# A change to a kernel

A Trainium2 kernel in Tile. Each change is traced through the code before it is run; then its result is given, and at the end why.

## The inputs

The reference program's inputs, by name, type and shape:

~~~text
L0_attn_x: float32 [4, 2048, 256]
L0_attn_weight_qkv: float32 [256, 768]
L0_attn_out_w: float32 [256, 256]
L0_attn_out_b: float32 [256]
L0_ffn_W_r: float32 [256, 256]
L0_ffn_W_k: float32 [256, 256]
L0_ffn_W_v: float32 [256, 256]
L0_ffn_mu_r: float32 [256]
L0_ffn_mu_k: float32 [256]
~~~

## The kernel

This version passes the check below.

~~~python
import concourse.bass as bass
import concourse.tile as tile
from concourse import mybir
from concourse.masks import make_identity
F32 = mybir.dt.float32
F32R = mybir.dt.float32r
F16 = mybir.dt.float16
I32 = mybir.dt.int32
AF = mybir.ActivationFunctionType
ALU = mybir.AluOpType
AX = mybir.AxisListType
B, N, D = 4, 2048, 256
P = 128
CH = 512
NCH = N // CH
QB = 256
NBLK = N // QB
NG = B * NBLK
KT = N // P
EPS = 1e-5
PSC = 32768.0
XA = 8
XB = 7
def build(tc, x, wqT, wkT, wvT, owT, out_b, w_rT, w_kT, w_vT, mu_r, mu_k, out):
    nc = tc.nc
    cp = tc.alloc_tile_pool(name="cp", bufs=1)
    pool = tc.alloc_tile_pool(name="mp", bufs=1)
    ps_s = tc.alloc_tile_pool(name="ps_s", bufs=2, space=bass.MemoryType.PSUM)
    ps_z = tc.alloc_tile_pool(name="ps_z", bufs=1, space=bass.MemoryType.PSUM)
    ps_m = tc.alloc_tile_pool(name="ps_m", bufs=2, space=bass.MemoryType.PSUM)
    def new(shape, dt, tag, name, bufs):
        return pool.tile(shape, dt, tag=tag, name=name, bufs=bufs)
    def new_m(name, shape=(P, 2, QB)):
        return ps_m.tile(list(shape), F32, tag="m", name=name)
    ident = cp.tile([P, P], F32, name="ident")
    nhalf = cp.tile([P, P], F32, name="nhalf")
    bias_bc = cp.tile([P, D], F32, name="bias_bc")
    mu_rs = cp.tile([P, 2], F32, name="mu_rs")
    mu_ks = cp.tile([P, 2], F32, name="mu_ks")
    GH = cp.tile([P, 2, D], F16, name="GH")
    GL = cp.tile([P, 2, D], F16, name="GL")
    esc = cp.tile([P, 1], F32, name="esc")
    nesc = cp.tile([P, 1], F32, name="nesc")
    ones = cp.tile([1, P], F32, name="ones")
    sm = cp.tile([P, 8], F32, name="sm")
    def pair_r(name):
        return cp.tile([P, 2, D], F32R, name=name + "H"), cp.tile([P, 2, D], F32R, name=name + "L")
    Wvo, Wr, Wk, Wv = (pair_r(n) for n in ("Wvo", "Wr", "Wk", "Wv"))
    def mm_group(out_ap, pairs):
        for i, (l, r) in enumerate(pairs):
            nc.tensor.matmul(out_ap, l, r, start=(i == 0), stop=(i == len(pairs) - 1))
    def three(a, b):
        return ((a[0], b[0]), (a[0], b[1]), (a[1], b[0]))
    X, XT, TT, PTs, DEN, Z, CARRY, AS, E = {}, {}, {}, {}, {}, {}, {}, {}, {}
    def rows(t, g, n):
        b, q = divmod(g, N // n)
        return t[b, q * n:(q + 1) * n, :].rearrange("(j p) d -> p j d", p=P)
    def stats(src, name):
        n = src.shape[1]
        st = new([P, n, 6], F32, f"st{n}", "st" + name, 2)
        mv = new([P, n, 2], F32, f"mv{n}", "mv" + name, 6)
        for j in range(n):
            nc.vector.bn_stats(st[:, j, :], src[:, j, :])
        for j in range(n):
            nc.vector.bn_aggr(mv[:, j, :], st[:, j, :])
        ve = new([P, 2, n], F32, f"ve{n}", "ve" + name, 6)
        nc.vector.tensor_scalar(ve[:, 0, :], mv[:, :, 1], EPS, None, ALU.add)
        nc.vector.tensor_scalar(ve[:, 1, :], mv[:, :, 0], -1.0, None, ALU.mult)
        rs = new([P, n], F32, f"rs{n}", "rs" + name, 6)
        nc.gpsimd.tensor_tensor(rs, ve[:, 0, :], nhalf[:, 0:n], ALU.pow)
        nm = new([P, n], F32, f"nm{n}", "nm" + name, 6)
        nc.gpsimd.tensor_tensor(nm, ve[:, 1, :], rs, ALU.mult)
        return nm, rs
    def eng(e):
        return {"dve": nc.vector, "pool": nc.gpsimd}[e]
    def norm(e, dst, src, nm, rs, j):
        if e == "act":
            nc.scalar.activation(dst, src, AF.Identity, bias=nm[:, j:j + 1], scale=rs[:, j:j + 1])
        else:
            eng(e).tensor_scalar(dst, src, rs[:, j:j + 1], nm[:, j:j + 1], ALU.mult, ALU.add)
    def half(T, g, tag):
        if g % 2 == 0:
            T[g // 2] = new([P, 4, 3, P], F16, tag, f"{tag}{g // 2}", 8)
        return T[g // 2][:, 2 * (g % 2):2 * (g % 2) + 2]
    def a_load(g):
        AS[g] = {"x": new([P, 2, D], F32, "xa", f"xa{g}", XA)}
        nc.sync.dma_start(out=AS[g]["x"], in_=rows(x, g, QB))
    def a_stats(g):
        AS[g]["st"] = stats(AS[g]["x"], f"a{g}")
    def a_norm(g, e1="pool", e2="pool"):
        S = AS[g]
        nm, rs = S["st"]
        S["X"] = half(X, g, "X")
        for j in range(2):
            norm(e1, S["X"][:, j, 0:2, :].rearrange("p a d -> p (a d)"), S["x"][:, j, :], nm, rs, j)
        for j in range(2):
            xh = S["x"][:, j, P:D]
            norm(e2, xh, xh, nm, rs, j)
    def a_split(g, e="dve"):
        Xh = AS[g]["X"]
        eng(e).tensor_tensor(Xh[:, :, 2, :], AS[g]["x"][:, :, P:D], Xh[:, :, 1, :], ALU.subtract)
    def a_tr(g):
        nc.sync.dma_start_transpose(out=half(XT, g, "XT").rearrange("p j a t -> p (j a) t"),
                                    in_=AS.pop(g)["X"].rearrange("p j a d -> p (j a d)"))
    def t_mm(g):
        js = slice(2 * (g % 2), 2 * (g % 2) + 2)
        xl, xhH, xhL = (XT[g // 2][:, js, a, :] for a in range(3))
        ps = new_m(f"tps{g}")
        for m in range(2):
            ms = slice(m * P, (m + 1) * P)
            mm_group(ps[:, m, :], [(GH[:, 0, ms], xl), (GL[:, 0, ms], xl), (GH[:, 1, ms], xhH),
                                   (GL[:, 1, ms], xhH), (GH[:, 1, ms], xhL)])
        TT[g] = ps
    def t_hi(g):
        tH = new([P, 2, QB], F16, "tH", f"tH{g}", 2)
        nc.scalar.copy(tH, TT[g])
        TT[g] = (TT[g], tH)
    def t_lo(g):
        ps, tH = TT[g]
        tL = new([P, 2, QB], F16, "tL", f"tL{g}", 2)
        nc.vector.tensor_tensor(tL, ps, tH, ALU.subtract)
        TT[g] = (tH, tL)
    def s_mm(g, i, h, s):
        tH, tL = TT[g]
        qs = slice(i * P, (i + 1) * P)
        for k in range(2):
            xl, xhH, xhL = (XT[(g // NBLK) * NCH + 2 * h + k][:, :, a, :] for a in range(3))
            mm_group(s[:, k, :], [(tH[:, 0, qs], xl), (tL[:, 0, qs], xl), (tH[:, 1, qs], xhH),
                                  (tL[:, 1, qs], xhH), (tH[:, 1, qs], xhL)])
    def pv(g, kts, cs=(0, 1)):
        if g not in Z:
            Z[g] = ps_z.tile([P, 2, 512], F32, tag="z", name=f"z{g}")
        z, PT = Z[g], PTs[g]
        for kt in kts:
            xl, xhH, xhL = (X[(g // NBLK) * NCH + kt // 4][:, kt % 4, a, :] for a in range(3))
            pH, pL = PT[:, kt // 8, kt % 8, :], PT[:, kt // 8, 8 + kt % 8, :]
            for c in cs:
                prs = ((xhH, pH), (xhH, pL), (xhL, pH)) if c else ((xl, pH), (xl, pL))
                for n, (a, p) in enumerate(prs):
                    nc.tensor.matmul(z[:, c, 0:QB], a, p, start=(kt == 0 and n == 0),
                                     stop=(kt == KT - 1 and n == len(prs) - 1))
    def hl_pair(name):
        return new([P, 2, QB], F32R, "H", "H" + name, 5), new([P, 2, QB], F32R, "L", "L" + name, 5)
    def tok_mm(ps, A, W):
        for j in range(2):
            ts = slice(j * P, (j + 1) * P)
            mm_group(ps[:, j, :], [(a[:, c, ts], w[:, c, :]) for c in range(2) for a, w in three(A, W)])
    class Block:
        def __init__(self, g):
            self.g = g
            self.q = g % NBLK
        def t(self, tag, bufs=2, dt=F32):
            return new([P, 2, QB], dt, tag, f"{tag}{self.g}_", bufs)
        def load(self):
            self.x = self.t("x", XB)
            nc.sync.dma_start(out=self.x, in_=rows(x, self.g, QB))
        def zout(self, cs=slice(0, 2)):
            if cs.start == 0:
                self.z = hl_pair(f"z{self.g}")
            (H, L), z = self.z, Z[self.g][:, cs, 0:QB]
            nc.scalar.copy(H[:, cs, :], z)
            nc.vector.tensor_tensor(L[:, cs, :], z, H[:, cs, :].bitcast(F32), ALU.subtract)
        def proj(self):
            self.ps = new_m(f"op{self.g}")
            tok_mm(self.ps, self.z, Wvo)
        def y_ln2(self):
            g = self.g
            dn = DEN[g]
            ds = new([P, 2], F32, "ds", f"ds{g}", 2)
            nc.vector.tensor_tensor(ds, dn[:, :, 0], dn[:, :, 1], ALU.add)
            nc.vector.tensor_scalar(ds, ds, PSC, None, ALU.mult)
            rd = new([P, 2], F32, "rd", f"rd{g}", 2)
            nc.vector.reciprocal(rd, ds)
            self.y = self.t("y")
            for j in range(2):
                nc.vector.scalar_tensor_tensor(self.y[:, j, :], self.ps[:, j, :], rd[:, j:j + 1], bias_bc,
                                               ALU.mult, ALU.add)
            self.st = stats(self.y, f"b{g}")
        def x1(self, ns=("act", "act"), e="pool"):
            nm, rs = self.st
            for j in range(2):
                norm(ns[j], self.y[:, j, :], self.y[:, j, :], nm, rs, j)
            eng(e).tensor_tensor(self.x, self.x, self.y, ALU.add)
        def ln3(self):
            self.st = stats(self.x, f"c{self.g}")
        def h_norm(self, ns=("act", "act")):
            nm, rs = self.st
            self.h = self.t("h")
            for j in range(2):
                norm(ns[j], self.h[:, j, :], self.x[:, j, :], nm, rs, j)
        def h_tr(self):
            self.ps = new_m(f"ht{self.g}")
            for c in range(2):
                for j in range(2):
                    nc.tensor.transpose(self.ps[:, c, j * P:(j + 1) * P], self.h[:, j, c * P:(c + 1) * P], ident)
        def h_out(self, e="pool"):
            g = self.g
            self.hT = hT = new([P, 2, QB + 1], F32, "hT", f"hT{g}", 2)
            if self.q == 0:
                nc.gpsimd.memset(hT[:, :, 0:1], 0.0)
            else:
                nc.gpsimd.tensor_copy(hT[:, :, 0:1], E[g - 1].hT[:, :, QB:QB + 1])
            nc.scalar.copy(hT[:, :, 1:QB + 1], self.ps)
            self.dd = self.t("dd", 1)
            eng(e).tensor_tensor(self.dd, hT[:, :, 1:QB + 1], hT[:, :, 0:QB], ALU.subtract)
        def mix(self, nm, mu):
            m = self.t("m" + nm, 1)
            for c in range(2):
                nc.vector.scalar_tensor_tensor(m[:, c, :], self.dd[:, c, :], mu[:, c:c + 1],
                                               self.hT[:, c, 0:QB], ALU.mult, ALU.add)
            return m
        def k_mix(self):
            self.k = self.split("k", self.mix("k", mu_ks), "dve")
        def r_mix(self):
            self.r = self.split("r", self.mix("r", mu_rs), "pool")
        def mixes(self):
            self.mk, self.mr = self.mix("k", mu_ks), self.mix("r", mu_rs)
        def split(self, nm, m, e="pool"):
            H, L = hl_pair(f"{nm}{self.g}")
            nc.scalar.copy(H, m)
            eng(e).tensor_tensor(L, m, H.bitcast(F32), ALU.subtract)
            return H, L
        def splits(self):
            self.k, self.r = self.split("k", self.mk), self.split("r", self.mr)
        def k_mm(self):
            self.ps = new_m(f"k{self.g}")
            for m in range(2):
                ms = slice(m * P, (m + 1) * P)
                mm_group(self.ps[:, m, :], [(w[:, c, ms], a[:, c, :]) for c in range(2) for w, a in three(Wk, self.k)])
        def k_act(self):
            self.ka = ka = self.t("ka", 1)
            self.kas = hl_pair(f"ka{self.g}")
            nc.scalar.activation(ka, self.ps, AF.Relu)
            nc.vector.scalar_tensor_tensor(ka, self.ps, 0.0, ka, ALU.max, ALU.mult)
            nc.scalar.copy(self.kas[0], ka)
        def k_lo(self):
            H, L = self.kas
            nc.vector.tensor_tensor(L, self.ka, H.bitcast(F32), ALU.subtract)
        def r_mm(self):
            self.ps = new_m(f"r{self.g}")
            tok_mm(self.ps, self.r, Wr)
        def r_act(self):
            self.th = self.t("th", 1)
            nc.scalar.activation(self.th, self.ps, AF.Tanh, scale=0.5)
        def o_mm(self):
            self.ps = new_m(f"o{self.g}")
            tok_mm(self.ps, self.kas, Wv)
        def y4(self):
            self.y = self.t("y4")
            nc.vector.scalar_tensor_tensor(self.y, self.th, 1.0, self.ps, ALU.add, ALU.mult)
        def ln4(self):
            self.st = stats(self.y, f"d{self.g}")
        def fin(self, **kw):
            self.x1(**kw)
        def store(self):
            nc.sync.dma_start(out=rows(out, self.g, QB), in_=self.x)
    srcs = {"wq": wqT, "wk": wkT, "wv": wvT, "ow": owT, "w_k": w_kT, "w_r": w_rT, "w_v": w_vT}
    tags = {"wq": ("mk", 1), "wk": ("mr", 1), "wv": ("h", 2), "ow": ("y", 2), "w_k": ("ka", 1), "w_r": ("th", 1),
            "w_v": ("y4", 2), "w16": ("x", XB), "wvo": ("dd", 1)}
    W = {}
    def scratch(k):
        tag, bufs = tags[k]
        W[k] = new([P, 2, D], F32, tag, "scr_" + k, bufs)
    def w_load(eng_q, *ks):
        for k in ks:
            scratch(k)
            eng_q.dma_start(out=W[k], in_=srcs[k].rearrange("(c p) d -> p c d", p=P))
    def low(k, n, copy):
        w16 = W["w16"].rearrange("p c d -> p (c d)").bitcast(F16).rearrange("p (a c d) -> p a c d", a=4, c=2)[:, n]
        copy(w16, W[k][:, :, 0:P])
        copy(W[k][:, :, 0:P], w16)
    def outer(ps, a, b):
        for c in range(2):
            mm_group(ps[:, c, :], [(a[:, e, c * P:(c + 1) * P], b[:, e, :]) for e in range(2)])
    def split_w(src, pair):
        nc.scalar.copy(pair[0], src)
        nc.vector.tensor_tensor(pair[1], src, pair[0].bitcast(F32), ALU.subtract)
    def g_scale(gps):
        gm, gb, p2, rp = (sm[:, i:i + 1] for i in range(4))
        gmx = sm[0:1, 4:5]
        nc.vector.tensor_reduce(gm, gps, AX.XY, ALU.max, apply_absolute_value=True)
        mt = new_m("mt", (1, P))
        nc.tensor.transpose(mt, gm, ident)
        yield
        nc.vector.tensor_reduce(gmx, mt, AX.X, ALU.max)
        gbp = new_m("gbp", (P, 1))
        nc.tensor.matmul(gbp, ones, gmx, start=True, stop=True)
        yield
        nc.vector.tensor_scalar(gb, gbp, 2.0 ** -100, None, ALU.max)
        nc.vector.tensor_scalar(p2.bitcast(I32), gb.bitcast(I32), 0x7F800000, None, ALU.bitwise_and)
        nc.vector.reciprocal(rp, p2)
        nc.vector.tensor_scalar(rp, rp, 64.0, None, ALU.mult)
        nc.scalar.activation(GH, gps, AF.Copy, scale=rp)
        yield
        nc.vector.scalar_tensor_tensor(GL, gps, rp, GH, ALU.mult, ALU.subtract)
        nc.vector.tensor_scalar(esc, p2, 1.0 / 1024.0, None, ALU.mult)
        nc.vector.tensor_scalar(nesc, p2, -1.0 / 1024.0, None, ALU.mult)
        yield
    def head():
        nc.gpsimd.memset(nhalf, -0.5)
        nc.scalar.activation(ones, nhalf[0:1, :], AF.Copy, scale=-2.0)
        make_identity(nc, ident)
        scratch("w16")
        w_load(nc.sync, "wq")
        w_load(nc.scalar, "wk")
        for g in range(NBLK):
            a_load(g)
        low("wq", 0, nc.scalar.copy)
        low("wk", 1, nc.scalar.copy)
        gps = new_m("gps")
        outer(gps, W["wq"], W["wk"])
        gs = g_scale(gps)
        def n1(g):
            a_norm(g, "act", "pool" if g in POOLED else "dve")
        def n2(g):
            a_split(g, "pool" if g in POOLED else "dve")
            a_tr(g)
        POOLED = (2, 4, 6)
        a_stats(0)
        a_stats(1)
        n1(0)
        a_stats(2)
        n2(0)
        n1(1)
        next(gs)
        n2(1)
        a_stats(3)
        n1(2)
        n2(2)
        next(gs)
        a_stats(4)
        n1(3)
        next(gs)
        n2(3)
        a_stats(5)
        n1(4)
        next(gs)
        t_mm(0)
        n2(4)
        a_stats(6)
        n1(5)
        t_hi(0)
        n2(5)
        a_stats(7)
        t_lo(0)
        n1(6)
        n2(6)
        n1(7)
        n2(7)
        w_load(nc.sync, "wv", "ow", "w_k", "w_r", "w_v")
        nc.sync.dma_start(out=bias_bc, in_=out_b.partition_broadcast(P))
        nc.sync.dma_start(out=mu_ks, in_=mu_k.rearrange("(c p) -> p c", p=P))
        nc.sync.dma_start(out=mu_rs, in_=mu_r.rearrange("(c p) -> p c", p=P))
        low("wv", 2, nc.scalar.copy)
        a_load(NBLK)
    def rest_1():
        scratch("wvo")
        nc.scalar.copy(W["wvo"], W["vps"])
        split_w(W["wvo"], Wvo)
    def rest_2():
        split_w(W["w_k"], Wk)
        split_w(W["w_r"], Wr)
    def rest_3():
        nc.vector.tensor_scalar(W["w_v"], W["w_v"], 0.5, None, ALU.mult)
        split_w(W["w_v"], Wv)
    def hooks(it, i):
        e0, e1, e2, e3 = (E.get(it - d) for d in (2, 3, 4, 5))
        w1, pa, ms, w3, pb, end = [], [], [], [], [], []
        def on(e, lst, *names):
            if e is not None:
                lst += [getattr(e, n) for n in names]
        if i == 0:
            on(e0, w1, "zout")
            on(e3, w1, "y4")
            on(e1, w1, "h_norm")
            on(e0, pa, "proj")
            on(e1, pa, "h_tr")
            on(e1, ms, "h_out")
            on(e0, w3, "y_ln2")
            on(e3, w3, "ln4")
            on(e2, pb, "k_mm")
        else:
            on(e2, w1, "k_act")
            on(e0, w1, "x1")
            on(e3, w1, "fin")
            on(e2, pa, "r_mm")
            on(e2, ms, "r_act")
            on(e2, w3, "k_lo")
            on(e1, w3, "mixes")
            on(e0, w3, "ln3")
            on(e2, pb, "o_mm")
            on(e1, end, "splits")
            on(e3, end, "store")
            on(E.get(it), end, "load")
            if 1 <= it < NG - 1:
                pa.insert(0, lambda: t_mm(it + 1))
                ms.insert(0, lambda: t_hi(it + 1))
                w3.insert(0, lambda: t_lo(it + 1))
        if it == 1:
            pb.append(rest_2 if i else rest_1)
        elif it == 2 and i == 0:
            pb.append(rest_3)
        b, q = divmod(it, NBLK)
        s = 2 * q + i
        for j in range(NBLK):
            g = (b + 1) * NBLK + j
            s0 = 2 * j if j < NBLK - 1 else 2 * j - 1
            for gg, s1 in ((g, s0 + (g == NBLK)), (g + NBLK, s0 + 2 * NBLK)):
                if NBLK <= gg < NG:
                    k = s - s1
                    if k == -1:
                        end.append(lambda g=gg: a_load(g))
                    elif k == 0:
                        w3.append(lambda g=gg: a_stats(g))
                    elif k == 1:
                        w1.append(lambda g=gg: a_norm(g))
                        w3.append(lambda g=gg: a_split(g))
                        end.append(lambda g=gg: a_tr(g))
        return w1, pa, ms, w3, pb, end
    def run(fs):
        for f in fs:
            f()
    class Scores:
        def __init__(self, g, i):
            self.g, self.i, self.n = g, i, f"{g}_{i}"
            if i == 0:
                E[g] = Block(g)
                PTs[g] = new([P, 2, KT, QB], F16, "PT", f"PT{g}", 2)
                DEN[g] = new([P, 2, 2], F32, "den", f"den{g}", 3)
            self.mx = new([P, 2], F32, "mx", f"mx{self.n}", 3)
            self.s, self.p, self.hl = [None] * 2, [None] * 2, [None] * 2
        def mm(self, h, pl=ps_s, tag="s"):
            self.s[h] = pl.tile([P, 2, 512], F32, tag=tag, name=f"s{self.n}_{h}")
            s_mm(self.g, self.i, h, self.s[h])
        def max(self, h):
            nc.vector.tensor_reduce(self.mx[:, h:h + 1], self.s[h], AX.XY, ALU.max)
        def bias(self):
            self.bb = new([P, 1], F32, "bb", f"bb{self.n}", 3)
            nc.vector.tensor_scalar(self.bb, self.mx[:, 0:1], self.mx[:, 1:2], nesc, ALU.max, ALU.mult)
        def exp(self, h):
            self.p[h] = new([P, 1024], F32, "p", f"p{self.n}_{h}", 3)
            nc.scalar.activation(self.p[h], self.s[h].rearrange("p a q -> p (a q)"), AF.Exp, bias=self.bb, scale=esc,
                                 accum_out=DEN[self.g][:, self.i, h:h + 1])
        def hi(self, h):
            self.hl[h] = new([P, 2, 1024], F16, "hl", f"hl{self.n}_{h}", 3)
            nc.scalar.activation(self.hl[h][:, 0, :], self.p[h], AF.Copy, scale=PSC)
        def lo(self, h):
            hl = self.hl[h]
            nc.vector.scalar_tensor_tensor(hl[:, 1, :], self.p[h], PSC, hl[:, 0, :], ALU.mult, ALU.subtract)
            nc.sync.dma_start_transpose(out=PTs[self.g][:, h, :, self.i * P:(self.i + 1) * P],
                                        in_=hl.rearrange("p a k -> p (a k)"))
    def first():
        s0, s1 = Scores(0, 0), Scores(0, 1)
        h0, h1 = hooks(0, 0), hooks(0, 1)
        s0.mm(0)
        s0.mm(1)
        t_mm(1)
        s1.mm(0, ps_z, "z")
        W["vps"] = new_m("vps")
        outer(W["vps"], W["wv"], W["ow"])
        s1.mm(1)
        s0.max(0)
        s0.max(1)
        s0.bias()
        s1.max(0)
        for h in range(2):
            s0.exp(h)
            s0.hi(h)
        t_hi(1)
        s0.lo(0)
        s1.max(1)
        s1.bias()
        s0.lo(1)
        t_lo(1)
        for h in range(2):
            s1.exp(h)
            s1.hi(h)
            s1.lo(h)
        for fs in h0 + h1:
            run(fs)
    def step(it, i):
        w1, pa, ms, w3, pb, end = hooks(it, i)
        last = (it, i) == (NG - 1, 1)
        run(w1)
        if it < NG:
            sc = Scores(it, i)
            for h in range(2):
                sc.mm(h)
                sc.max(h)
            sc.bias()
            for h in range(2):
                sc.exp(h)
                if last:
                    sc.hi(h)
                    sc.lo(h)
        run(pa)
        if 1 <= it <= NG:
            pv(it - 1, range(8 * i, 8 * i + 8))
        run(ms)
        run(w3)
        run(pb)
        if not last:
            for h in range(2):
                sc.hi(h)
                sc.lo(h)
        run(end)
    def tail():
        e27, e28, e29, e30, e31 = (E[g] for g in range(NG - 5, NG))
        mid, lo, hi = ("dve", "act"), slice(0, 1), slice(1, 2)
        g = NG - 1
        e30.zout()
        e30.proj()
        e30.y_ln2()
        e29.h_norm()
        e29.h_tr()
        e29.h_out()
        e28.k_mm()
        e28.k_act()
        e28.r_mm()
        e28.r_act()
        e28.k_lo()
        e27.y4()
        e30.x1(e="dve")
        e30.ln3()
        e27.ln4()
        pv(g, range(KT), (0,))
        e29.mixes()
        e29.splits()
        e28.o_mm()
        e27.fin()
        e27.store()
        e31.zout(lo)
        e30.h_norm(mid)
        e30.h_tr()
        pv(g, range(KT), (1,))
        e28.y4()
        e30.h_out("dve")
        e28.ln4()
        e30.k_mix()
        e30.r_mix()
        e28.fin()
        e28.store()
        e31.zout(hi)
        e31.proj()
        e31.y_ln2()
        e29.k_mm()
        e29.k_act()
        e29.r_mm()
        e29.r_act()
        e31.x1(mid, "dve")
        e31.ln3()
        e29.k_lo()
        e29.o_mm()
        e30.k_mm()
        e31.h_norm(mid)
        e31.h_tr()
        e30.k_act()
        e31.h_out("dve")
        e31.k_mix()
        e30.r_mm()
        e30.r_act()
        e30.k_lo()
        e31.r_mix()
        e31.k_mm()
        e30.o_mm()
        e29.y4()
        e31.k_act()
        e31.k_lo()
        e29.ln4()
        e31.r_mm()
        e31.r_act()
        e31.o_mm()
        e30.y4()
        e29.fin()
        e29.store()
        e30.ln4()
        e31.y4()
        e31.ln4()
        e30.fin(ns=mid)
        e30.store()
        e31.fin(ns=mid, e="dve")
        e31.store()
    with tc.manual_schedule():
        head()
        first()
        for it in range(1, NG):
            for i in range(2):
                step(it, i)
        tail()
    for pl in (ps_m, ps_z, ps_s, pool, cp):
        pl.release()
def kernel(**inputs):
    import numpy as np
    import concourse.bacc as _bacc
    from concourse.bass_utils import run_bass_kernel_spmd as _run
    a = {k[3:]: np.asarray(v) for k, v in inputs.items()}
    S = D // 4
    def roll(v, ax):
        return np.roll(v, S, axis=ax)
    def cc(v):
        return np.ascontiguousarray(v)
    wT = roll(a["attn_weight_qkv"].T, 1)
    arrays = {
        "x": cc(roll(a["attn_x"], 2)),
        "wqT": cc(wT[0:D]), "wkT": cc(wT[D:2 * D]), "wvT": cc(wT[2 * D:3 * D]),
        "owT": cc(roll(a["attn_out_w"].T, 1)),
        "out_b": cc(roll(a["attn_out_b"], 0)),
        "w_rT": cc(roll(roll(a["ffn_W_r"].T, 0), 1)),
        "w_kT": cc(roll(roll(a["ffn_W_k"].T, 0), 1)),
        "w_vT": cc(roll(roll(a["ffn_W_v"].T, 0), 1)),
        "mu_r": cc(roll(a["ffn_mu_r"], 0)),
        "mu_k": cc(roll(a["ffn_mu_k"], 0)),
    }
    nc = _bacc.Bacc("TRN2", target_bir_lowering=False, num_devices=1)
    ins = {}
    feed = {}
    for k, v in arrays.items():
        ins[k] = nc.dram_tensor(f"in_{k}_dram", v.shape, mybir.dt.from_np(v.dtype), kind="ExternalInput").ap()
        feed[f"in_{k}_dram"] = v
    out = nc.dram_tensor("out_0_dram", (B, N, D), F32, kind="ExternalOutput").ap()
    with tile.TileContext(nc) as tc:
        build(tc, out=out, **ins)
    r = _run(nc, [feed], core_ids=[0])
    return np.ascontiguousarray(np.roll(r.results[0]["out_0_dram"], -S, axis=2))
~~~

## The check

Each version is built for the chip and then run in the instruction-level simulator with its race detector on. The run must end, and the outputs must be finite and agree with the reference within bounds. A version can fail by a data race, a semaphore race, a deadlock, NaN or inf, wrong values, a read of memory that it has not written, or a refusal by the build. The simulator fills memory that was never written with NaN and refuses most reads of bytes that still belong to an earlier tile. Tile gives a tile its slot at its first write; tiles of one tag take their slots in the order in which the code first writes them, while other ready work may be reordered; a deadlock over slots is found when the kernel is built.

## Change 1, to the kernel above

~~~diff
--- before.py
+++ after.py
@@ -140,7 +140,7 @@
                     nc.tensor.matmul(z[:, c, 0:QB], a, p, start=(kt == 0 and n == 0),
                                      stop=(kt == KT - 1 and n == len(prs) - 1))
     def hl_pair(name):
-        return new([P, 2, QB], F32R, "H", "H" + name, 5), new([P, 2, QB], F32R, "L", "L" + name, 5)
+        return new([P, 2, QB], F32R, "H", "H" + name, 6), new([P, 2, QB], F32R, "L", "L" + name, 6)
     def tok_mm(ps, A, W):
         for j in range(2):
             ts = slice(j * P, (j + 1) * P)
@@ -438,7 +438,7 @@
             self.bb = new([P, 1], F32, "bb", f"bb{self.n}", 3)
             nc.vector.tensor_scalar(self.bb, self.mx[:, 0:1], self.mx[:, 1:2], nesc, ALU.max, ALU.mult)
         def exp(self, h):
-            self.p[h] = new([P, 1024], F32, "p", f"p{self.n}_{h}", 3)
+            self.p[h] = new([P, 1024], F32, "p", f"p{self.n}_{h}", 2)
             nc.scalar.activation(self.p[h], self.s[h].rearrange("p a q -> p (a q)"), AF.Exp, bias=self.bb, scale=esc,
                                  accum_out=DEN[self.g][:, self.i, h:h + 1])
         def hi(self, h):
@@ -509,68 +509,68 @@
         mid, lo, hi = ("dve", "act"), slice(0, 1), slice(1, 2)
         g = NG - 1
         e30.zout()
+        pv(g, range(KT), (0,))
         e30.proj()
         e30.y_ln2()
-        e29.h_norm()
+        e29.h_norm(mid)
         e29.h_tr()
-        e29.h_out()
+        e29.h_out("dve")
         e28.k_mm()
+        e27.y4()
+        e31.zout(lo)
         e28.k_act()
+        pv(g, range(KT), (1,))
+        e30.x1(mid, "dve")
+        e30.ln3()
+        e28.k_lo()
+        e27.ln4()
+        e29.k_mix()
         e28.r_mm()
         e28.r_act()
-        e28.k_lo()
-        e27.y4()
-        e30.x1(e="dve")
-        e30.ln3()
-        e27.ln4()
-        pv(g, range(KT), (0,))
-        e29.mixes()
-        e29.splits()
         e28.o_mm()
-        e27.fin()
-        e27.store()
-        e31.zout(lo)
-        e30.h_norm(mid)
-        e30.h_tr()
-        pv(g, range(KT), (1,))
-        e28.y4()
-        e30.h_out("dve")
-        e28.ln4()
-        e30.k_mix()
-        e30.r_mix()
-        e28.fin()
-        e28.store()
         e31.zout(hi)
         e31.proj()
         e31.y_ln2()
+        e27.fin()
+        e27.store()
+        e29.r_mix()
+        e30.h_norm(mid)
+        e30.h_tr()
+        e30.h_out("dve")
         e29.k_mm()
         e29.k_act()
+        e31.x1(mid, "dve")
+        e31.ln3()
+        e28.y4()
+        e28.ln4()
+        e30.k_mix()
+        e29.k_lo()
         e29.r_mm()
         e29.r_act()
-        e31.x1(mid, "dve")
-        e31.ln3()
-        e29.k_lo()
+        e31.h_norm(mid)
         e29.o_mm()
+        e30.r_mix()
         e30.k_mm()
-        e31.h_norm(mid)
+        e30.k_act()
         e31.h_tr()
-        e30.k_act()
         e31.h_out("dve")
+        e28.fin()
+        e28.store()
         e31.k_mix()
+        e30.k_lo()
         e30.r_mm()
+        e29.y4()
         e30.r_act()
-        e30.k_lo()
         e31.r_mix()
+        e30.o_mm()
         e31.k_mm()
-        e30.o_mm()
-        e29.y4()
         e31.k_act()
         e31.k_lo()
-        e29.ln4()
         e31.r_mm()
+        e30.y4()
         e31.r_act()
         e31.o_mm()
-        e30.y4()
+        e29.ln4()
         e29.fin()
         e29.store()
         e30.ln4()
~~~

### Trace

1. The hunks.
   - `hl_pair`: tags "H" and "L" go from 5 to 6 slots, each [128, 2, 256] F32R.
   - `exp`: tag "p" goes from 3 to 2 slots, each [128, 1024] F32.
   - `tail`: the calls are reordered. `e29.mixes`/`e29.splits` become `k_mix` and `r_mix`. `e29.h_norm` and `e30.x1` now take `mid`. `e29.h_out` takes "dve". Tags touched include "m" and "z" (PSUM) and H, L, h, hT, dd, mk, mr, ka, th, y, y4 and the statistics tags.

2. Space. An H or L slot is 2·256·4 = 2048 bytes per partition, so two tags gain 4096 bytes. A p slot is 1024·4 = 4096 bytes, and one is removed. The sum is unchanged to the byte. The scratch table `tags` names neither "H", "L" nor "p", so slot sizes there do not shift.

3. Tag "p" with two slots. Question: can a third p tile be first written while two still have readers later in the code?
   - In `first`: `s0.exp(0)`, `s0.hi(0)`, `s0.exp(1)`, `s0.hi(1)`, then `s0.lo(0)` and `s0.lo(1)`, and only then `s1.exp(0)`. Both p tiles have had their last read, in `lo`, by that point.
   - A middle step: `exp(0)` and `exp(1)` fill both slots, the end of the step runs `hi`, `lo` for h = 0, 1, and the next step's `exp` follows.
   - In step (31, 1), each `exp` is followed at once by its `hi` and `lo`. At most two are live, and every slot wait points backwards in the code.

4. State entering `tail`. Step (31, 0) ran `proj`/`y_ln2` for block 29, `h_tr`/`h_out` for 28, `k_mm` for 27. Step (31, 1) ran `k_act`, `r_mm`, `o_mm` for 27, `x1`/`ln3` for 29, `mixes`/`splits` for 28, and `fin`/`store` for 26. So o27 holds one "m" slot, k28 and r28 hold H/L slots, and block 29's `st` is from `ln3`.

5. Tag "z", one slot. `e30.zout()` reads all of Z[30], then `pv(g, range(KT), (0,))` first writes Z[31]. The slot wait is on copies earlier in the code that need no later matmul. `proj` of 30 now queues on PE behind `pv`, and that `pv` needs only X and PT31, whose transposes were issued in step (31, 1).
   - Z is [P, 2, 512] F32, one 2 KiB bank per c. `e31.zout(lo)` reads bank c = 0 after the c = 0 group; `pv(..., (1,))` writes the other bank. The Trainium skill's PSUM page puts collisions at bank × quadrant, so these two may overlap. Each c group starts with its own `start` in its own bank, so no bits are cleared under the other. `zout(hi)` follows the second `pv`.

6. Tag "m", two slots. Question: o27 is unread until `e27.y4()`, yet op30, ht29 and k28 are allocated first; does that block?
   - op30 takes the free slot and `y_ln2` frees it; ht29 takes it and `e29.h_out` frees it; k28 takes it. `e27.y4()` then frees o27's slot, and `k_act` frees k28's. Slots come from a free pool, so the held one does not have to be next in turn.
   - r28 is freed by `r_act`; o28 stays. op31, ht30, k29 use the other slot, each freed by `y_ln2`, `h_out`, `k_act` before the next. `e28.y4()` frees o28.
   - r29 freed by `r_act`; o29 stays; k30 and ht31 pass through the other slot. r30 joins o29: two live. `e29.y4()` frees o29, `e30.r_act()` frees r30.
   - o30 and k31: two live; `e31.k_act` frees k31; r31 joins o30; `e30.y4` and `e31.r_act` free both before or around o31. No allocation finds two tiles whose readers come later.

7. `self.ps` is overwritten by each matmul method. For each block, every reader follows its own writer before the next: 29 goes ht, `h_out`, k, `k_act`, r, `r_act`, o, `y4`; 30 and 31 go op, `y_ln2` and then the same chain. No `y4` picks up a different product.

8. Tag "th", one slot. `e28.r_act` follows `e27.y4`; `e29.r_act` follows `e28.y4`; `e29.y4()` was placed between `e30.r_mm` and `e30.r_act`; `e30.y4()` precedes `e31.r_act`. Each new write follows the last read of the old tile.

9. Tag "ka", one slot. `e28.k_lo` precedes `e29.k_act`; `e29.k_lo` precedes `e30.k_act`; `e30.k_lo` precedes `e31.k_act`. Each `k_lo` also precedes its `o_mm`, so the L half is written before PE reads it.

10. Tags "dd" (1) and "hT" (2). dd29 is written in `e29.h_out`, read by `k_mix` and `r_mix` of 29, both before `e30.h_out`. dd30's readers both precede `e31.h_out`. hT30 needs hT28 gone: its last reader is the column copy in `e29.h_out`. hT31 needs hT29 gone: `e29.r_mix` and `e30.h_out` precede. Each copied column comes from the previous block, and `h_out` runs 29, 30, 31.

11. H/L with six slots. Live counts: k28, r28, z30 = 3; after `proj` and `e28.k_mm` only r28; then z31, ka28, k29 give 4; `r_mm`, `o_mm`, `proj` reduce it to k29; r29, ka29, k30 reach 3; later r30, ka30, k31, r31 stay at 3 or fewer. Six is ample. `e31.zout(lo)` creates `self.z` and `zout(hi)` fills the c = 1 half before `e31.proj()`.

12. "y4", two slots: 27 is released at `e27.fin`, 28 at `e28.fin` before `e29.y4`; 29 and 30 are then live; `e29.fin` precedes `e31.y4`. "y": y30's last read in `e30.x1` precedes `e31.y_ln2`. "h" tiles each end at their `h_tr`. Statistics hold about three of six slots.

13. `self.st` ordering: for 30 and 31 it is `y_ln2`, `x1`, `ln3`, `h_norm`, later `ln4`, `fin`; for 29 `h_norm` uses the entry value and `ln4` precedes `fin`; 27 and 28 go `y4`, `ln4`, `fin`, `store`. All values match.

14. Operands. `mid` sends j = 0 to VectorE's `tensor_scalar` with [P, 1] scalars and j = 1 to ScalarE, both on SBUF. `r_mix` puts the subtraction on GpSimd with SBUF m, H and L only, so PSUM is not touched there.

15. Forecast. Every slot wait points to an earlier line, every value is written under its name before its read, and space is level. The riskiest new access is ht29 being written while o27 is still held; `y_ln2` of 30, which frees op30's slot, closes it. The version is expected to pass.

Verdict before the run: it passes the check (chance of passing: 94 in 100).

### Result

The version passed the check.

## Why change 1 passed

A near version deadlocked:

~~~text
DeadlockException: Deadlock detected!
Tile o30_11178 (needed by I-11179, InstMatmult from kernel.py::51) is waiting for a slot of tag 'm' of pool 'ps_m' (bufs=2); all of that tag's slots are held by o29_11095, r30_11156.
Tile th30__11169 (needed by I-11170, InstActivation from kernel.py::244) is waiting for a slot of tag 'th' of pool 'mp' (bufs=1); all of that tag's slots are held by th29__11090.
If the tiles on a line above must be live at the same time, raise bufs= for their tag or give some of them another tag.
  line 621, in kernel: with tile.TileContext(nc) as tc:
~~~

From that version to this one:

~~~diff
--- before.py
+++ after.py
@@ -560,4 +560,5 @@
         e30.k_lo()
         e30.r_mm()
+        e29.y4()
         e30.r_act()
         e31.r_mix()
@@ -565,14 +566,13 @@
         e31.k_mm()
         e31.k_act()
-        e29.y4()
         e31.k_lo()
         e31.r_mm()
+        e30.y4()
+        e31.r_act()
         e31.o_mm()
         e29.ln4()
         e29.fin()
         e29.store()
-        e30.y4()
         e30.ln4()
-        e31.r_act()
         e31.y4()
         e31.ln4()
~~~

The tightest place is the end of `tail`. Tag "th" has one slot and "m" has two, and `e30.r_act()` needs th29's slot while o29 and r30 fill "m". The printed line `e29.y4()` between `e30.r_mm()` and `e30.r_act()` keeps it right: it is the last read of both th29 and o29.

In the near version `e29.y4()` stood after `e31.k_act()`. The message reports th30 waiting for th29, and o30 waiting for o29 and r30. r30 is released by `e30.r_act`, which is the instruction waiting for th30. The code supplies the rest, the likely remaining link: `e29.y4` sat on VectorE behind `k_act`'s `scalar_tensor_tensor`. That instruction needs k31, issued on PE behind o30, and a Relu queued on ScalarE behind `e30.r_act`. The cycle is closed.

The rule comes from the code and the message: a slot wait is fatal when the releasing reader is queued behind work that depends on the waiter. A later reader alone is not fatal. The first kernel also ran `e30.r_act()` before `e29.y4()`, but there `e29.y4()` preceded `e31.k_act()`, so VectorE could reach it.

On a chip. No chip run of this version is shown, and a pass in the simulator leaves that open.

The trace in hindsight. The forecast was right. Step 8 decided it, placing `e29.y4()` "between `e30.r_mm` and `e30.r_act`", and step 6 counted the "m" slots that the same line frees.

Step 15 is false in calling "ht29 being written while o27 is still held" the riskiest new access: the first kernel also ran `e29.h_tr()` before `e27.y4()`, so it is not new. The near version's run puts the risk at th30 and o30. Step 5 is false in a detail: not all of PT31's transposes were issued in step (31, 1), because the `lo` calls of step (31, 0) issued those for i = 0. Both steps still come before that `pv`, so its conclusion stands.

The recounts of steps 2, 3, 9, 10, 11 and 12 hold: 4096 bytes gained and 4096 given up, at most two p tiles live, at most four H/L pairs. The pass settles those slot counts for this build.

To carry over. When calls in a hand-ordered tail are moved and tags have one or two slots, find for each waiting first write the reader that frees the slot, and check that this reader's engine queue holds nothing earlier that depends on the waiting write.
